# A change to a kernel

A Trainium2 kernel in raw Bass. Each change is traced through the code before it is run; then its result is given, and at the end why.

## The inputs

From the reference program:

~~~python
kernel_name = 'mk_adaln_d1_jaxref_r8_9622e4'
~~~

The reference program's inputs, by name, type and shape:

~~~text
L0_attn_input: float32 [8, 512, 128]
L0_attn_qkv: float32 [128, 3, 16, 64]
L0_attn_q_bias: float32 [16, 64]
L0_attn_positional: float32 [32, 16, 64]
L0_attn_out_kernel: float32 [1024, 128]
L0_attn_out_bias: float32 [128]
L0_ffn_Wg: float32 [128, 16]
L0_ffn_bg: float32 [16]
L0_ffn_W1: float32 [16, 128, 512]
L0_ffn_b1: float32 [16, 512]
L0_ffn_W2: float32 [16, 512, 128]
L0_ffn_b2: float32 [16, 128]
L0_c: float32 [8, 128]
L0_wmod: float32 [128, 768]
~~~

## The kernel

This version passes the check below. Parts that the changes do not touch are left out, as marked.

~~~python
from contextlib import ExitStack
import numpy as np
import concourse.bass as bass
from concourse import mybir
F32 = mybir.dt.float32
F32R = mybir.dt.float32r
BF16 = mybir.dt.bfloat16
U32 = mybir.dt.uint32
ALU = mybir.AluOpType
ACT = mybir.ActivationFunctionType
AX = mybir.AxisListType
P = 128
B, S, D = 8, 512, 128
HEADS, HD, FREQS = 16, 64, 32
PAIRS = HEADS // 2
NJ = B * PAIRS
TILES = B * S // P
QT = S // P
E, FF = 16, 512
CAP = B * S // E
NB = FF // P
ST = CAP // P
EPS = 1e-5
C_QKV = (3.0 * D * HD * HEADS) ** -0.25
C_OUT = (HEADS * HD * D) ** -0.25
NEG = -1e30
BIG = 3e38
WP = 2 * P + P
# ... lines 29 to 38 left out
V_FIRST = [(0, 0), (0, 3), (0, 1), (0, 2)]
V_OF = [(0, 0, 3)] + [(0, 1, t) for t in range(4)] + [(1, 0, t) for t in range(3)]
WALL = 3 * P + 2 * FREQS
# ... lines 42 to 44 left out
def program(nc, x_d, xt_d, wall_d, wv_d, cols_d, wo_d, bo_d, wg_d, bg_d, w1_d, w2_d, b2_d, wmod_d,
            consts_d, ktab_d, iota_d, out_d):
    ctx = ExitStack()
    with ctx:
        def sb(name, shape, dt=F32):
            return ctx.enter_context(nc.sbuf_tensor(name, shape, dt))
        def sem(name):
            return ctx.enter_context(nc.semaphore(name))
        x = sb("x", [P, TILES, D])
        modb = sb("modb", [P, B, 3, D])
        whi = sb("whi", [P, PAIRS, WP], F32R)
        wlo = sb("wlo", [P, PAIRS, WP], F32R)
        wvhi = sb("wvhi", [P, HEADS * HD], F32R)
        wvlo = sb("wvlo", [P, HEADS * HD], F32R)
        raw = sb("raw", [P, PAIRS * WALL + HEADS * HD])
        wall = raw[:, 0:PAIRS * WALL].rearrange("p (a w) -> p a w", a=PAIRS)
        wv = raw[:, PAIRS * WALL:]
# ... lines 62 to 64 left out
        consts = sb("consts", [P, 128 + 512 + 512 + 16 + 128 + TILES])
        ident = consts[:, 0:128]
# ... lines 67 to 71 left out
        smallT = sb("smallT", [P, 96])
# ... lines 73 to 76 left out
        silu = sb("silu", [P, 4, B])
        mrow = sb("mrow", [B, 3, D])
        gtmp = sb("gtmp", [P, 2, B])
        modT = sb("modT", [P, 5, B])
        stats = sb("stats", [P, 2, QT, 6])
        mom = sb("mom", [P, 2, QT, 2])
        rstd = sb("rstd", [P, 2, QT])
        vare = sb("vare", [P, 2, QT])
        mhalf = sb("mhalf", [P, QT])
        hn = sb("hn", [P, S])
        vhi = sb("vhi", [P, S], F32R)
        vlo = sb("vlo", [P, S], F32R)
# ... lines 89 to 96 left out
        h2T = sb("h2T", [P, S])
        wgc = sb("wgc", [P, B, 2 * E])
        c0 = sb("c0", [P, B, E])
        bga = sb("bga", [P, B])
        xh = sb("xh", [P, QT, D])
        xn = sb("xn", [P, QT, D])
# ... lines 103 to 110 left out
        ones16 = sb("ones16", [P, P], BF16)
        qx = sb("qx", [P, 2, S])
        qhi = sb("qhi", [P, 2, S - P], F32R)
        qlo = sb("qlo", [P, 2, S - P], F32R)
        kx = sb("kx", [P, 2, P])
        khi = sb("khi", [P, 2, S], F32R)
        klo = sb("klo", [P, 2, S], F32R)
# ... lines 118 to 142 left out
        bank = [ctx.enter_context(nc.psum_tensor(f"bank{i}", [P, 512], F32)) for i in range(8)]
        scb, trb, prb, otb, opb = bank[0:2], bank[2:4], bank[4:6], bank[6], bank[7]
        free = [*trb, *prb, *scb]
        xtb = prb[1]
        half_o = [otb, scb[1]]
        V_INTO = [opb, prb[1], trb[0], trb[1]]
# ... lines 149 to 155 stand in the diff
                 "xlh iota oneh h2h h2l lim nml tok xl0 xl1 xl2 xl3 xl4 thr w0 w1 w2 w3 w4 w5 w6 w7 w1h w1l tx xt xl hm hr ym y yi ysc0 ysc1 ysc2 ysc3").split()
# ... lines 157 to 167 left out
        def waits(eng, *pairs):
            for name, value in pairs:
                wait(eng, name, value)
# ... lines 171 to 173 left out
        def q_cols(a0, a1, h):
            return (slice(None), slice(a0, a1), slice(h * P, h * P + HD))
        def q_raw(a0, a1, h):
            return (slice(None), slice(a0, a1), slice(h * HD, (h + 1) * HD))
        def g_of(tile, a0, a1):
# ... lines 179 to 185 stand in the diff
        def one(tile, b, *rest):
            return tile[(slice(None), bass.ds(b, 1)) + rest]
# ... lines 188 to 192 left out
        def _(sp):
# ... lines 194 to 201 stand in the diff
            sp.dma_start(wv, wv_d).then_inc(s["w_v"], 16)
            sp.dma_start(wall[:, 4:PAIRS, :], wall_d[:, 4:PAIRS, :]).then_inc(s["wall2"], 16)
# ... lines 204 to 211 stand in the diff
                    .then_inc(s[f"w{slot}"], 16)
# ... lines 213 to 218 left out
            def rows_of(e):
                return xbuf.rearrange("(e t p) w -> e p t w", p=P, t=ST)[e]
            def early_rows(e):
                sp.dma_start(slots[:, e, :, 0:D], rows_of(e)[:, :, 0:D]).then_inc(s["xlh"], 16)
            def other_columns(e):
# ... lines 224 to 230 stand in the diff
                    sp.wait_ge(s["mrow"], 16)
                    sp.dma_start(modb[:, :, :, :].rearrange("p b a d -> p (b a d)"),
                                 mod_dram.rearrange("(o b) w -> o (b w)", o=1).to_broadcast([P, B * 3 * D]))\
                        .then_inc(s["modb"], 16)
                    sp.wait_ge(s["zero"], 2)
                    for q in range(4):
                        sp.dma_start(xbuf.rearrange("(p r) w -> p r w", p=P)[:, 8 * q:8 * q + 8, :],
                                     fill[:, None, :].to_broadcast([P, 8, RW])).then_inc(s["filled"], 16)
                    sp.wait_ge(s["flo"], 3)
                    sp.wait_ge(s["wlo_k"], 2)
# ... lines 241 to 247 stand in the diff
                    store(b)
# ... lines 249 to 283 left out
        def _(gp):
            def root(i, n, added=False):
                gp.wait_ge(s["pch"], 1)
                if not added:
                    gp.wait_ge(s[f"rst{i + 1}"], n)
                    gp.tensor_scalar(vare[:, i, :], mom[:, i, :, 1], EPS, None, ALU.add).then_inc(s[f"va{i + 1}"], 1)
                gp.wait_ge(s[f"va{i + 1}"], n)
                gp.tensor_tensor(rstd[:, i, :], vare[:, i, :], mhalf[:, :], ALU.pow).then_inc(s[f"rs{i + 1}"], 1)
# ... lines 292 to 307 stand in the diff
                half = n & 1
                waits(gp, ("pch", 1), ("vhi", n + 1), ("vlo", n + 1))
# ... lines 310 to 314 left out
                gp.tensor_tensor(vlo[:, :], hn[:, :], vhi[:, :], ALU.subtract).then_inc(s["vlo"], 1)
            def biased(b):
                waits(gp, ("xtl", 16 * b), ("bga", 1))
                gp.tensor_scalar(h2T[:, :], h2T[:, :], bga[:, b - 1:b], None, ALU.add).then_inc(s["xtb"], 1)
# ... lines 319 to 346 left out
            def low_q(j, h):
                waits(gp, ("pch", 1), ("qh", 2 * j + h + 1))
                gp.tensor_tensor(qlo[:, h, :], qx[:, h, P:S], qhi[:, h, :], ALU.subtract).then_inc(s["ql"], 1)
            def divide(j, par, h, *others):
                waits(gp, ("pch", 1), ("rc", 2 * j + h + 1), *others)
                for q in range(QT):
                    part = prob[:, par, h, QOFF[q]:QOFF[q] + P * (q + 1)]
                    end = gp.tensor_scalar(part, part, rsum[:, par, 4 * h + q:4 * h + q + 1], 1.0,
                                           ALU.mult, ALU.mult)
                end.then_inc(s["nm"], 1)
# ... lines 357 to 367 stand in the diff
                        if a in (5, 6):
# ... lines 369 to 387 left out
                    if not (last and a == PAIRS - 1):
                        low_q(j + 1, 0)
                    if last and a == PAIRS - 1:
# ... lines 391 to 401 stand in the diff
            modulate_last()
# ... lines 403 to 406 left out
            def expert(e, r):
                waits(gp, ("pch", 1), ("yi", e + 1))
                for t in range(ST):
                    gp.wait_ge(s["y"], ST * e + t + 1)
                    gp.indirect_dma_start(out=out_d.rearrange("b s d -> (b s) d"),
                                          out_offset=bass.IndirectOffsetOnAxis(ap=yidx[:, r, t:t + 1], axis=0),
                                          in_=ye[r][:, t, :], in_offset=None,
                                          bounds_check=B * S - 1, oob_is_err=False).then_inc(s[f"ysc{r}"], 16)
            for e in range(E):
                expert(e, e % 4)
            for r in range(4):
# ... lines 418 to 427 stand in the diff
                act.activation(g_of(whi, a0, a1), g_mm(a0, a1), ACT.Copy).then_inc(s[name], 1)
            def bias_g(a0, a1, after):
# ... lines 430 to 438 stand in the diff
            act.wait_ge(s["small"], 16)
            act.activation(silu[:, 0, :], smallT[:, 8:16], ACT.Exp, scale=-1.0).then_inc(s["e_silu"], 1)
            act.activation(qbias[0:HD, :, :], smallT[0:HD, 80:96].rearrange("p (h a) -> p h a", h=2), ACT.Copy,
                           scale=1.0 / C_QKV).then_inc(s["bias"], 1)
            act.wait_ge(s["wall0"], 16)
            act.activation(whi[:, 0, 0:2 * P].rearrange("p (h c) -> p h c", h=2)[:, :, 0:HD],
# ... lines 445 to 465 stand in the diff
                act.activation(qhi[:, h, :], qx[:, h, P:S], ACT.Copy).then_inc(s["qh"], 1)
            def evac_v(n, source, g, t):
# ... lines 468 to 484 stand in the diff
                if k == 3:
                    high_wq(4, PAIRS, 1)
# ... lines 487 to 536 left out
            def step(j, par, b, a, first, last):
                before, after = not (first and a == 0), not (last and a == PAIRS - 1)
                high_q(j, 1)
                for k in range(8):
# ... lines 541 to 564 left out
                    if k == 6 and a == 4 and not first:
                        gates(b)
                if after:
# ... lines 568 to 573 stand in the diff
            def high_wq(a0, a1, h):
# ... lines 575 to 592 stand in the diff
                act.activation(w1hi[:, r % 2, :, :], w1[:, r, :, :], ACT.Copy).then_inc(s["w1h"], 1)
# ... lines 594 to 623 left out
        def _(pe):
            def w_table(a0, a1):
                for a in range(a0, a1):
                    last = pe.matmul(g_mm(a, a + 1), wall[:, a, 2 * P:3 * P],
                                     wall[:, a, 3 * P:WALL].rearrange("p (h o f) -> p h o f", h=2, o=1)
                                     .to_broadcast([P, 2, 2, FREQS]), start=True, stop=True)
                last.then_inc(s["wg_mm"], 1)
            def b_table(a0, a1):
                for h in range(2):
                    for a in range(a0, a1):
                        for i in range(2):
                            last = pe.matmul(b_mm(a0)[i * FREQS:(i + 1) * FREQS, h, a:a + 1],
                                             wall[:, a, 3 * P + h * FREQS:3 * P + (h + 1) * FREQS],
                                             smallT[:, a:a + 1], start=True, stop=True)
                last.then_inc(s["wg_mm"], 1)
# ... lines 639 to 650 stand in the diff
                for i, m in enumerate(sections):
                    last = pe.matmul(out[:, i * B:(i + 1) * B], wmod[:, m, :], silu[:, 3, :], start=True, stop=True)
# ... lines 653 to 670 stand in the diff
                else:
                    hi, lo = (t[:, bass.ds(n & 1, 1), :].rearrange("p a s -> p (a s)") for t in (hhi, hlo))
                for i, (w, h) in enumerate(((whi, hi), (whi, lo), (wlo, hi))):
# ... lines 674 to 682 stand in the diff
                        pe.wait_ge(s["hld"], 2 * (n + 1))
                else:
                    wait(pe, "ve", ve)
                project(prb[h][:, :], a, slice(h * P, (h + 1) * P), n, "qp")
# ... lines 687 to 692 stand in the diff
                    last = pe.matmul(out[:, :], h[:, rows], w[:, cols], start=(i == 0), stop=(i == 2))
# ... lines 694 to 701 stand in the diff
                out = scb[k % 2][:, 0:P * (q + 1)]
# ... lines 703 to 783 left out
            def turn(b, first, last):
# ... lines 785 to 802 stand in the diff
                if first and m in range(1, 5):
# ... lines 804 to 817 stand in the diff
                        project_q(j + 1, n, m, 0)
                    if before and k in TURN:
                        transposes(j - 1, 1 - par, *divmod(TURN.index(k), 3))
                    if before and k == 1 and not (last and V_OF[a][0]):
# ... lines 822 to 830 stand in the diff
                        project_out(j - 2, (a - 2) % PAIRS)
                    if (a, k) == (2, 4) and not last:
                        pe.wait_ge(s["ve"], j + 4)
# ... lines 834 to 843 left out
                        first_step(k)
# ... lines 845 to 851 stand in the diff
                    if a == 2 and not last:
                        pe.wait_ge(s["hn"], b + 2)
                    if a in (1, 3, 4, 5) and not first:
                        pe.wait_ge(s[("x2", None, "le", "lge", "prx")[a - 1]], b)
# ... lines 856 to 874 stand in the diff
                              start=True, stop=True)
# ... lines 876 to 984 left out
# ... lines 985 to 997 stand in the diff
                for q in range(QT):
                    end = dve.bn_aggr(mom[:, i, q, :], stats[:, i, q, :])
                end.then_inc(s[f"rst{i + 1}"], 1)
            def add_eps(i, n):
                dve.wait_ge(s[f"rst{i + 1}"], n)
                dve.tensor_scalar(vare[:, i, :], mom[:, i, :, 1], EPS, None, ALU.add).then_inc(s[f"va{i + 1}"], 1)
            def x_of(n, q):
                return x[:, bass.ds(n * QT + q, 1), :].rearrange("p a d -> p (a d)")
            def stats1(n, tiles=range(QT)):
                for q in tiles:
                    end = stats_of(0, q, x_of(n, q))
                if q == QT - 1:
                    end.then_inc(s["st1"], 1)
                    dve.wait_ge(s["st1"], n + 1)
            def xhat1(n, tiles=range(QT)):
                dve.wait_ge(s["rs1"], n + 1)
                for q in tiles:
                    end = dve.tensor_scalar(xn[:, q, :], x_of(n, q), mom[:, 0, q, 0:1], rstd[:, 0, q:q + 1],
                                            ALU.subtract, ALU.mult)
                if q == QT - 1:
                    end.then_inc(s["xn"], 1)
# ... lines 1019 to 1028 stand in the diff
                                  ALU.subtract).then_inc(s["wlo"], 1)
            def low_g(a0, a1, source, after, name):
# ... lines 1031 to 1058 stand in the diff
                waits(dve, ("consts", 16), ("sc", 8 * j + k + 1), ("ex", 8 * j + k - 3))
                dve.tensor_tensor_reduce(out=srow[:, k % 4, 0:w], in0=scb[k % 2][:, 0:w], in1=mask[:, S - w:S],
                                         scale=-1.0, scalar=BIG, op0=ALU.add, op1=ALU.min,
# ... lines 1062 to 1066 left out
            def recip(j, par, h):
                dve.wait_ge(s["ex"], 8 * j + 4 * h + 4)
                dve.reciprocal(rsum[:, par, 4 * h:4 * h + 4], sums[:, par, 4 * h:4 * h + 4]).then_inc(s["rc"], 1)
            def evac_q(j, a, h):
                dve.wait_ge(s["qp"], 2 * j + h + 1)
# ... lines 1072 to 1079 stand in the diff
                dve.scalar_tensor_tensor(olo[:, :], otb[:, :], C_QKV * C_OUT, ohi[:, :], ALU.mult, ALU.subtract)\
# ... lines 1081 to 1186 left out
            def rows_low():
                dve.wait_ge(s["h2h"], 2)
                dve.tensor_tensor(h2lo, row[:, :, 0:D], h2hi, ALU.subtract).then_inc(s["h2l"], 1)
# ... lines 1190 to 1196 stand in the diff
                        dve.tensor_tensor(spread(scaled[:, half * B * E:(half + 1) * B * E]),
# ... lines 1198 to 1207 left out
                dve.tensor_scalar(bga[:, :], modT[:, 4, :], bo[:, 0:1], None, ALU.mult).then_inc(s["bga"], 1)
            def modulation(i):
                if i == 0:
                    dve.wait_ge(s["mev"], 1)
                    dve.tensor_copy(upper16[:, :], upper).then_inc(s["zero"], 1)
# ... lines 1213 to 1219 left out
                else:
                    link(dve.tensor_scalar(size, size, 0.25, None, ALU.max))
# ... lines 1222 to 1236 stand in the diff
                if (a, k) == (1, 3):
# ... lines 1238 to 1262 left out
            def step(j, par, b, a, first, last):
                before, after = not (first and a == 0), not (last and a == PAIRS - 1)
                for k in range(8):
# ... lines 1266 to 1272 left out
                    if k == KLO:
# ... lines 1274 to 1285 stand in the diff
                            evac_q(j + 1, (a + 1) % PAIRS, 0)
# ... lines 1287 to 1299 left out
            def low_wo():
# ... lines 1301 to 1324 stand in the diff
                dve.wait_ge(s["w1h"], e + 1)
# ... lines 1326 to 1329 left out
            def divide_last():
                dve.wait_ge(s["rc"], 2 * NJ)
                for q in range(QT):
                    part = prob[:, 1, 1, QOFF[q]:QOFF[q] + P * (q + 1)]
                    end = dve.tensor_scalar(part, part, rsum[:, 1, 4 + q:5 + q], None, ALU.mult)
# ... lines 1335 to 1409 left out
    consts = np.concatenate([np.eye(P), causal, qtab, desc, upper, token], axis=1)
# ... lines 1411 to 1418 left out
    wall = np.concatenate([q, k, q.transpose(2, 1, 0), post.reshape(P, PAIRS, 2 * FREQS)], axis=2)
    qb = i["L0_attn_q_bias"].reshape(PAIRS, 2, HD)
    heads = np.zeros((P, 2, PAIRS), np.float32)
# ... lines 1422 to 1436 left out
    consts, ktab, iota = host_constants()
# ... lines 1438 to 1446 left out
~~~

## The check

Each version is built for the chip and then run in the instruction-level simulator with its race detector on. The run must end, and the outputs must be finite and agree with the reference within bounds. A version can fail by a data race, a semaphore race, a deadlock, NaN or inf, wrong values, a read of memory that it has not written, or a refusal by the build. The simulator fills memory that was never written with NaN and refuses most reads of bytes that still belong to an earlier tile.

## Change 1, to the kernel above

~~~diff
--- before.py
+++ after.py
@@ -149,7 +149,7 @@
         xbuf = nc.dram_tensor("xbuf", [E * CAP, RW], F32).ap()
         mod_dram = nc.dram_tensor("mod_rows", [B, 3 * D], F32).ap()
         names = ("ident consts open small wall0 wall1 wall2 w_v ktab kxt wlq x0 x1 wmod wmodb misc b2 wo zero "
-                 "e_silu silu wg_mm bias xtl xtb bga scr csum wgc fhi flo whi wlo wlo_k mod_mm modT mev mrow modb gates "
+                 "e_silu silu wg_mm bias klt x0b xr st0 rst0 va0 rs0 xn0 t_x0 hn0 vh0 ql0 kx0 whp modR xtl xtb bga scr csum wgc fhi flo whi wlo wlo_k mod_mm modT mev mrow modb gates "
                  "st1 st2 rst1 rs1 xn t_x hn vhi vlo hld wv qh ql kl kt wos ol x2t t_a t_s nmr "
                  "sc tt ex rc nm tr evA evB pv oe qp qe kp ke vp ve op "
                  "dch pch va1 va2 x2 rst2 rs2 xh h2a h2 lt le lg lge lm lex oh gate gg pre prx idx scat filled x2st "
@@ -179,7 +179,7 @@
             return tile[:, a0:a1, 0:2 * P].rearrange("p a (h c) -> p a h c", h=2)[:, :, :, HD:P]
         def g_mm(a0, a1):
             i = a0 // 4
-            into = scb[1] if a0 == 0 else trb[i]
+            into = (scb[1] if a0 == 0 else trb[0], opb)[i]
             return into[:, (a0 - 4 * i) * P:(a1 - 4 * i) * P].rearrange("p (a h w) -> p a h w", h=2, w=HD)
         def b_mm(a0):
             return (prb[1] if a0 == 0 else otb)[HD:P, 480:496].rearrange("p (h a) -> p h a", h=2)
@@ -194,8 +194,8 @@
             sp.dma_start(x[:, 0:2, :], x_d[:, 0:2, :]).then_inc(s["x0"], 16)
             sp.dma_start(smallT[:, :], cols_d).then_inc(s["small"], 16)
             sp.dma_start(ident, consts_d[:, 0:128]).then_inc(s["ident"], 16)
+            sp.dma_start(consts[:, 512:], consts_d[:, 128:]).then_inc(s["consts"], 16)
             sp.dma_start(h2T[HD:P, :], ktab_d).then_inc(s["ktab"], 16)
-            sp.dma_start(consts[:, 512:], consts_d[:, 128:]).then_inc(s["consts"], 16)
             for h in range(2):
                 sp.dma_start(kx[HD:P, h, :], ktab_d[:, 0:P]).then_inc(s["kxt"], 16)
             sp.dma_start(wall[:, 1:4, :], wall_d[:, 1:4, :]).then_inc(s["wall1"], 16)
@@ -204,8 +204,9 @@
             sp.dma_start(bo[:, :], bo_d.rearrange("(p a) -> p a", a=1)).then_inc(s["misc"], 16)
             sp.dma_start(wg[:, :], wg_d).then_inc(s["misc"], 16)
             sp.dma_start(bg[:, :], bg_d.rearrange("(a n) -> a n", a=1).to_broadcast([P, E])).then_inc(s["misc"], 16)
-            sp.dma_start(x[:, QT:TILES, :], x_d[:, QT:TILES, :]).then_inc(s["x1"], 16)
+            sp.dma_start(x[:, QT:2 * QT, :], x_d[:, QT:2 * QT, :]).then_inc(s["x1"], 16)
             sp.dma_start(wo[:, :, :], wo_d).then_inc(s["wo"], 16)
+            sp.dma_start(x[:, 2 * QT:TILES, :], x_d[:, 2 * QT:TILES, :]).then_inc(s["xr"], 16)
             out_v = out_d.rearrange("b (t p) d -> p b t d", p=P)
             def load_w1(e, slot):
                 sp.dma_start(w1[:, slot, :, :], w1_d[e].rearrange("p (n d) -> p n d", n=NB))\
@@ -224,7 +225,7 @@
                 sp.dma_start(slots[:, e, :, D:RW], rows_of(e)[:, :, D:RW]).then_inc(s[f"xl{e}"], 16)
             def turn(b, first, last):
                 if first:
-                    sp.wait_ge(s["kt"], 4)
+                    sp.wait_ge(s["klt"], 2)
                     xt_of(0)
                     sp.wait_ge(s["gates"], 2)
                     sp.dma_start(mod_dram, mrow[:, :, :].rearrange("p a d -> p (a d)")).then_inc(s["mrow"], 16)
@@ -241,7 +242,8 @@
                     sp.wait_ge(s["wlo"], 4)
                     sp.wait_ge(s["wlq"], 2)
                     sp.wait_ge(s["wv"], 2)
-                    sp.wait_ge(s["wg_mm"], 5)
+                    sp.wait_ge(s["wg_mm"], 6)
+                    sp.wait_ge(s["vp"], 5)
                     for e in range(8):
                         load_w1(e, e)
                 else:
@@ -292,16 +294,32 @@
             gp.memset(mhalf[:, :], -0.5).then_inc(s["pch"], 1)
             gp.wait_ge(s["pch"], 1)
             gp.memset(consts[:, 128:512], 0.0).then_inc(s["open"], 1)
-            root(0, 1, True)
+            gp.wait_ge(s["va0"], 1)
+            gp.tensor_tensor(rstd[:, 0, 2:QT], vare[:, 0, 2:QT], mhalf[:, 2:QT], ALU.pow).then_inc(s["rs0"], 1)
+            gp.wait_ge(s["va1"], 1)
+            gp.tensor_tensor(rstd[:, 0, 0:2], vare[:, 0, 0:2], mhalf[:, 0:2], ALU.pow).then_inc(s["rs1"], 1)
+            heads = lambda t: t[:, 0, 0:2 * P].rearrange("p (h c) -> p h c", h=2)[:, :, 0:HD]
+            gp.wait_ge(s["fhi"], 1)
+            gp.tensor_tensor(heads(wlo), wall[:, 0, 0:P].rearrange("p (h d) -> p h d", h=2), heads(whi),
+                             ALU.subtract).then_inc(s["flo"], 1)
+            gp.wait_ge(s["fhi"], 2)
+            gp.tensor_tensor(wlo[:, 0, 2 * P:3 * P], wall[:, 0, P:2 * P], whi[:, 0, 2 * P:3 * P], ALU.subtract)\
+                .then_inc(s["flo"], 1)
+            def high_w(a0, a1):
+                for h in range(2):
+                    gp.tensor_copy(whi[q_cols(a0, a1, h)], wall[q_raw(a0, a1, h)]).then_inc(s["whp"], 1)
+                gp.tensor_copy(whi[:, a0:a1, 2 * P:3 * P], wall[:, a0:a1, P:2 * P]).then_inc(s["whp"], 1)
             def low_wq(a0, a1, h, after):
-                gp.wait_ge(s["whi"], after)
+                gp.wait_ge(s["whp"], after)
                 gp.tensor_tensor(wlo[q_cols(a0, a1, h)], wall[q_raw(a0, a1, h)], whi[q_cols(a0, a1, h)],
                                  ALU.subtract).then_inc(s["wlq"], 1)
-            def low_wv():
+            def split_wv():
+                gp.wait_ge(s["w_v"], 16)
+                gp.tensor_copy(wvhi[:, :], wv).then_inc(s["wv"], 1)
                 gp.wait_ge(s["wv"], 1)
                 gp.tensor_tensor(wvlo[:, :], wv, wvhi[:, :], ALU.subtract).then_inc(s["wv"], 1)
-            def low_wk(a0, a1, after):
-                gp.wait_ge(s["whi"], after)
+            def low_wk(a0, a1, name, after):
+                gp.wait_ge(s[name], after)
                 gp.tensor_tensor(wlo[:, a0:a1, 2 * P:3 * P], wall[:, a0:a1, P:2 * P], whi[:, a0:a1, 2 * P:3 * P],
                                  ALU.subtract).then_inc(s["wlo_k"], 1)
             def copy(n, i):
@@ -357,11 +375,14 @@
             def turn(b, first, last):
                 for a in range(PAIRS):
                     j = 8 * b + a
-                    low_q(j, 1)
+                    if j > 0:
+                        low_q(j, 1)
+                    if first and a == 1:
+                        split_wv()
                     if first and a in (1, 2):
                         copy(0, a - 1)
                     if first and a == 3:
-                        low_wk(4, PAIRS, 8)
+                        low_wk(4, PAIRS, "whi", 5)
                     if not last:
                         if a == 1:
                             root(0, b + 2)
@@ -391,11 +412,17 @@
                         gp.wait_ge(s["scat"], 64 * b)
                     else:
                         divide(j, a % 2, 1, *([("scat", 64 * b)] if a == 7 and not first else []))
+            gp.wait_ge(s["kt"], 2)
+            gp.tensor_tensor(klo[HD:P, 1, :], h2T[HD:P, :], khi[HD:P, 1, :], ALU.subtract).then_inc(s["klt"], 1)
+            waits(gp, ("pch", 1), ("qh", 1))
+            gp.tensor_tensor(qlo[:, 0, 0:2 * P], qx[:, 0, P:3 * P], qhi[:, 0, 0:2 * P], ALU.subtract)\
+                .then_inc(s["ql"], 1)
+            gp.wait_ge(s["wall1"], 16)
+            high_w(1, 4)
+            low_q(0, 1)
             low_wq(1, 4, 0, 1)
             low_wq(1, 4, 1, 2)
-            low_q(0, 0)
-            low_wk(1, 4, 3)
-            low_wv()
+            low_wk(1, 4, "whp", 3)
             batches(turn)
             gp.drain()
             root(1, B, True)
@@ -418,10 +445,10 @@
                 gp.wait_ge(s[f"ysc{r}"], 16 * ST * E // 4)
         @block.scalar
         def _(act):
-            act.dma_start(x[:, 2:QT, :], x_d[:, 2:QT, :]).then_inc(s["x0"], 16)
-            act.dma_start(wall[:, 0:1, :], wall_d[:, 0:1, :]).then_inc(s["wall0"], 16)
+            act.dma_start(x[:, 2:QT, :], x_d[:, 2:QT, :]).then_inc(s["x0b"], 16)
             wmod_v = wmod_d.rearrange("p (a b) -> p a b", a=6)
             act.dma_start(wmod[:, 0:2, :], wmod_v[:, 0:2, :]).then_inc(s["wmod"], 16)
+            act.dma_start(wall[:, 0:1, :], wall_d[:, 0:1, :]).then_inc(s["wall0"], 16)
             act.dma_start(wmod[:, 2:6, :], wmod_v[:, 2:6, :]).then_inc(s["wmodb"], 16)
             def high_g(a0, a1, after, name):
                 act.wait_ge(s["wg_mm"], after)
@@ -430,9 +457,6 @@
                 act.wait_ge(s["wg_mm"], after)
                 act.activation(qbias[HD:P, :, a0:a1],
                                b_mm(a0)[:, :, a0:a1], ACT.Copy, scale=1.0 / C_QKV).then_inc(s["bias"], 1)
-            def high_wv():
-                act.wait_ge(s["w_v"], 16)
-                act.activation(wvhi[:, :], wv, ACT.Copy).then_inc(s["wv"], 1)
             def high_wo():
                 act.wait_ge(s["wo"], 16)
                 act.activation(wohi[:, :, :], wo, ACT.Copy).then_inc(s["wos"], 1)
@@ -445,21 +469,33 @@
                            wall[:, 0, 0:P].rearrange("p (h d) -> p h d", h=2), ACT.Copy).then_inc(s["fhi"], 1)
             act.activation(whi[:, 0, 2 * P:3 * P], wall[:, 0, P:2 * P], ACT.Copy).then_inc(s["fhi"], 1)
             high_g(0, 1, 1, "fhi")
-            bias_g(0, 1, 2)
-            def normed(n, source=xtb):
+            act.wait_ge(s["mod_mm"], 1)
+            act.activation(modT[:, 0, :], bank[0][:, 0:B], ACT.Copy).then_inc(s["modT"], 1)
+            act.activation(modT[:, 1, :], bank[0][:, B:2 * B], ACT.Copy, bias=1.0).then_inc(s["modT"], 1)
+            def first_high():
+                act.wait_ge(s["t_x0"], 1)
+                act.wait_ge(s["modT"], 2)
+                act.activation(vhi[:, 2 * P:S], opb[:, 2 * P:S], ACT.Identity, bias=modT[:, 0, 0:1],
+                               scale=modT[:, 1, 0:1]).then_inc(s["vh0"], 1)
+                act.wait_ge(s["hn0"], 1)
+                act.activation(vhi[:, 0:2 * P], prb[0][:, 0:2 * P], ACT.Identity, bias=modT[:, 0, 0:1],
+                               scale=modT[:, 1, 0:1]).then_inc(s["vhi"], 1)
+            def normed(n):
                 act.wait_ge(s["t_x"], n + 1)
                 wait(act, "vlo", n)
-                act.activation(hn[:, :], source[:, :], ACT.Identity, bias=modT[:, 0, bass.ds(n, 1)],
+                if n == 1:
+                    act.wait_ge(s["vp"], 5)
+                act.activation(hn[:, :], xtb[:, :], ACT.Identity, bias=modT[:, 0, bass.ds(n, 1)],
                                scale=modT[:, 1, bass.ds(n, 1)]).then_inc(s["hn"], 1)
             def high(n):
                 act.wait_ge(s["hn"], n + 1)
                 wait(act, "vp", 8 * n)
                 wait(act, "hld", 2 * n)
                 act.activation(vhi[:, :], hn[:, :], ACT.Copy).then_inc(s["vhi"], 1)
-            def evac_k(j, h):
+            def evac_k(j, h, source=prb[0]):
                 act.wait_ge(s["kp"], j + 1)
-                act.activation(khi[0:HD, h, :], prb[0][h * HD:(h + 1) * HD, :], ACT.Copy, scale=C_QKV)
-                act.activation(kx[0:HD, h, :], prb[0][h * HD:(h + 1) * HD, 0:P], ACT.Copy, scale=C_QKV)\
+                act.activation(khi[0:HD, h, :], source[h * HD:(h + 1) * HD, :], ACT.Copy, scale=C_QKV)
+                act.activation(kx[0:HD, h, :], source[h * HD:(h + 1) * HD, 0:P], ACT.Copy, scale=C_QKV)\
                     .then_inc(s["ke"], 1)
             def high_q(j, h):
                 act.wait_ge(s["qe"], 2 * j + h + 1)
@@ -468,17 +504,21 @@
                 act.wait_ge(s["vp"], n)
                 act.activation(v[:, g, t, :], source[:, :], ACT.Copy).then_inc(s["ve"], 1)
             def first_step(k):
+                if k == 1:
+                    high_g(1, 4, 3, "whi")
                 if k == 2:
-                    bias_g(1, PAIRS, 4)
-                if k == 3:
-                    high_g(4, PAIRS, 5, "whi")
-                if k == 4:
-                    act.wait_ge(s["wall2"], 16)
+                    bias_g(1, 4, 4)
                 if k >= 4:
                     evac_v(k - 3, V_INTO[k - 4], *V_FIRST[k - 4])
             def second_step(k):
                 if k == 1:
                     high_wo()
+                if k == 3:
+                    high_g(4, PAIRS, 5, "whi")
+                if k == 4:
+                    bias_g(4, PAIRS, 6)
+                if k == 5:
+                    act.wait_ge(s["wall2"], 16)
             def third_step(k):
                 if k == 2:
                     high_wq(4, PAIRS, 0)
@@ -568,6 +608,8 @@
                     evac_k(j + 1, 1)
                 if before:
                     evac_o(j - 1)
+            first_high()
+            bias_g(0, 1, 2)
             act.wait_ge(s["ktab"], 16)
             for h in range(2):
                 act.activation(khi[HD:P, h, :], h2T[HD:P, :], ACT.Copy).then_inc(s["kt"], 1)
@@ -575,18 +617,12 @@
                 act.activation(whi[q_cols(a0, a1, h)], wall[q_raw(a0, a1, h)], ACT.Copy).then_inc(s["whi"], 1)
             def high_wk(a0, a1):
                 act.activation(whi[:, a0:a1, 2 * P:3 * P], wall[:, a0:a1, P:2 * P], ACT.Copy).then_inc(s["whi"], 1)
-            act.wait_ge(s["modT"], 2)
-            normed(0, opb)
-            high(0)
-            act.wait_ge(s["wall1"], 16)
-            high_wq(1, 4, 0)
-            high_wq(1, 4, 1)
-            high_wk(1, 4)
-            high_wv()
+            act.wait_ge(s["kp"], 1)
+            act.wait_ge(s["kxt"], 32)
+            act.activation(khi[0:HD, 0, :], opb[0:HD, :], ACT.Copy, scale=C_QKV).then_inc(s["ke"], 1)
             high_q(0, 0)
-            evac_k(0, 0)
-            evac_k(0, 1)
-            high_g(1, 4, 3, "whi")
+            act.activation(kx[0:HD, 0, :], opb[0:HD, 0:P], ACT.Copy, scale=C_QKV).then_inc(s["kx0"], 1)
+            evac_k(0, 1, opb)
             batches(turn)
             def high_w1(r, landed):
                 act.wait_ge(s[f"w{r}"], landed)
@@ -639,12 +675,14 @@
             def idle(n, into=prb[0]):
                 for _ in range(n):
                     pe.matmul(into[:, 0:P], ones16[:, :], ones16[:, :], start=True, stop=True)
-            pe.wait_ge(s["zero"], 2)
-            idle(36)
+            def idle_wide(n):
+                for _ in range(n):
+                    pe.matmul(prb[0][:, :].rearrange("p (t c) -> p t c", t=QT), ones16[:, :],
+                              ones16[:, None, :].to_broadcast([P, QT, P]), start=True, stop=True)
+            pe.wait_ge(s["zero"], 1)
+            idle_wide(10)
             pe.wait_ge(s["wall0"], 16)
             w_table(0, 1)
-            pe.wait_ge(s["small"], 16)
-            b_table(0, 1)
             pe.wait_ge(s["silu"], 1)
             pe.wait_ge(s["wmod"], 16)
             def mod_table(out, *sections):
@@ -653,18 +691,46 @@
                 last.then_inc(s["mod_mm"], 1)
             mod_table(bank[0], 0, 1)
             pe.wait_ge(s["ident"], 16)
-            idle(20)
-            def turn_x(n, out=xtb):
+            def turn_x(n):
                 pe.wait_ge(s["xn"], n + 1)
                 for q in range(QT):
-                    last = pe.transpose(out[:, q * P:(q + 1) * P], xn[:, q, :], ident)
+                    last = pe.transpose(xtb[:, q * P:(q + 1) * P], xn[:, q, :], ident)
                 last.then_inc(s["t_x"], 1)
-            turn_x(0, opb)
+            pe.wait_ge(s["xn0"], 1)
+            for q in (2, 3):
+                last = pe.transpose(opb[:, q * P:(q + 1) * P], xn[:, q, :], ident)
+            last.then_inc(s["t_x0"], 1)
+            pe.wait_ge(s["xn"], 1)
+            for q in (0, 1):
+                last = pe.transpose(prb[0][:, q * P:(q + 1) * P], xn[:, q, :], ident)
+            last.then_inc(s["t_x"], 1)
+            pe.wait_ge(s["small"], 16)
+            b_table(0, 1)
+            idle(4, trb[0])
+            def first_products():
+                k_of = lambda w, x_, i: pe.matmul(opb[:, :], w[:, 0, 2 * P:3 * P], x_, start=(i == 0), stop=(i == 2))
+                q_of = lambda h, w, x_, i: pe.matmul(prb[h][:, :], w[:, 0, h * P:(h + 1) * P], x_,
+                                                     start=(i == 0), stop=(i == 2))
+                pe.wait_ge(s["fhi"], 3)
+                pe.wait_ge(s["flo"], 3)
+                pe.wait_ge(s["hn"], 1)
+                pe.wait_ge(s["vhi"], 1)
+                k_of(whi, vhi[:, :], 0)
+                k_of(wlo, vhi[:, :], 1)
+                q_of(0, whi, vhi[:, :], 0)
+                pe.wait_ge(s["vlo"], 1)
+                k_of(whi, vlo[:, :], 2).then_inc(s["kp"], 1)
+                q_of(0, wlo, vhi[:, :], 1)
+                q_of(0, whi, vlo[:, :], 2).then_inc(s["qp"], 1)
+                pe.wait_ge(s["bias"], 2)
+                q_of(1, whi, vhi[:, :], 0)
+                q_of(1, wlo, vhi[:, :], 1)
+                q_of(1, whi, vlo[:, :], 2).then_inc(s["qp"], 1)
+            first_products()
             pe.wait_ge(s["wmodb"], 16)
             mod_table(trb[1], 3, 4, 2)
             pe.matmul(otb[0:B, 0:3 * D], silu[:, 3, :], wmod[:, 3:6, :].rearrange("p a d -> p (a d)"),
                       start=True, stop=True).then_inc(s["mod_mm"], 1)
-            idle(8)
             def project(out, a, cols, n, name):
                 if n is None:
                     hi, lo = vhi[:, :], vlo[:, :]
@@ -674,9 +740,7 @@
                     last = pe.matmul(out, w[:, a, cols], h, start=(i == 0), stop=(i == 2))
                 last.then_inc(s[name], 1)
             def project_q(j, n, a, h, ve=0):
-                if n is None and j == 0:
-                    pe.wait_ge(s["vlo"], 1)
-                elif h == 0:
+                if h == 0:
                     if j > 1:
                         pe.wait_ge(s["kl"], 2 * j)
                     if n is not None and (a == 0 or j == 5):
@@ -687,6 +751,9 @@
             def project_k(j, n, a):
                 pe.wait_ge(s["qe"], 2 * j + 1)
                 project(prb[0][:, :], a, slice(2 * P, 3 * P), n, "kp")
+            def plain_v(out, g, t):
+                pe.matmul(out[:, :], hn[:, t * P:(t + 1) * P], wv[:, g * S:(g + 1) * S], start=True, stop=True)\
+                    .then_inc(s["vp"], 1)
             def project_v(out, g, t):
                 cols, rows = slice(g * S, (g + 1) * S), slice(t * P, (t + 1) * P)
                 for i, (h, w) in enumerate(((vhi, wvhi), (vhi, wvlo), (vlo, wvhi))):
@@ -694,8 +761,13 @@
                 last.then_inc(s["vp"], 1)
             def scores(j, k):
                 h, q = k // QT, ORDER[k % QT]
+                if j == 0 and k == 0:
+                    pe.wait_ge(s["ql0"], 1)
+                elif k % QT == 0 or (j == 0 and k == 1):
+                    pe.wait_ge(s["ql"], 2 * j + h + 1)
+                if j == 0 and k == 3:
+                    pe.wait_ge(s["kx0"], 1)
                 if k % QT == 0:
-                    pe.wait_ge(s["ql"], 2 * j + h + 1)
                     if k == 0 or j in (0, NJ - 1):
                         pe.wait_ge(s["kl"], 2 * j + h + 1)
                 wait(pe, "tt", 8 * j + k - 1)
@@ -785,18 +857,27 @@
                 for a in range(PAIRS):
                     step(8 * b + a, a % 2, b, a, first, last)
             def first_step(k):
-                if k == 2:
-                    pe.wait_ge(s["modT"], 3)
-                    w_table(4, PAIRS)
+                if k == 0:
+                    pe.wait_ge(s["wall1"], 16)
+                    w_table(1, 4)
+                if k == 1:
+                    b_table(1, 4)
                 if k == 4:
-                    pe.wait_ge(s["wv"], 2)
+                    pe.wait_ge(s["w_v"], 16)
                 if k == 5:
                     pe.wait_ge(s["qe"], 2)
                 if k == 7:
-                    pe.wait_ge(s["whi"], 5)
-                    pe.wait_ge(s["wlo"], 2)
+                    pe.wait_ge(s["modR"], 1)
                 if k >= 4:
-                    project_v(V_INTO[k - 4], *V_FIRST[k - 4])
+                    plain_v(V_INTO[k - 4], *V_FIRST[k - 4])
+            def second_step(k):
+                if k == 1:
+                    pe.wait_ge(s["wall2"], 16)
+                    pe.wait_ge(s["ve"], 1)
+                    w_table(4, PAIRS)
+                if k == 2:
+                    pe.wait_ge(s["bias"], 3)
+                    b_table(4, PAIRS)
             def step(j, par, b, a, first, last):
                 before, after = not (first and a == 0), not (last and a == PAIRS - 1)
                 n, m = (b, a + 1) if a + 1 < PAIRS else (b + 1, 0)
@@ -804,14 +885,14 @@
                     n = None
                 for k in range(8):
                     if k == 4 and a == 3 and first:
-                        pe.wait_ge(s["whi"], 8)
+                        pe.wait_ge(s["whi"], 5)
                         pe.wait_ge(s["wlo"], 4)
                         pe.wait_ge(s["wlo_k"], 2)
                     if k == 4 and before and after:
                         project_q(j + 1, n, m, 0)
                     scores(j, k)
                     if k == 4 and a == 0 and first:
-                        pe.wait_ge(s["whi"], 4)
+                        pe.wait_ge(s["whi"], 1)
                         pe.wait_ge(s["wlo"], 1)
                         pe.wait_ge(s["wlq"], 2)
                         pe.wait_ge(s["wlo_k"], 1)
@@ -822,9 +903,17 @@
                         pe.wait_ge(s["qe"], 2 * j + 2)
                         if a == 5:
                             pe.wait_ge(s["vlo"], b + 2)
-                        project_v(prb[1], *V_OF[a][1:])
+                        if first and a == 2:
+                            pe.wait_ge(s["wv"], 2)
+                        if first and a == 1:
+                            plain_v(prb[1], *V_OF[a][1:])
+                        else:
+                            project_v(prb[1], *V_OF[a][1:])
+                    if first and a == 1:
+                        second_step(k)
                     if first and (a, k) == (2, 2):
                         pe.wait_ge(s["wos"], 2)
+                        pe.wait_ge(s["wlo"], 2)
                     if k == 2 and not (first and a < 2):
                         if a == 2 and not first:
                             pe.wait_ge(s["x2t"], b)
@@ -845,7 +934,7 @@
                     if first and (a, k) == (1, 7):
                         pe.wait_ge(s["misc"], 48)
                         pe.wait_ge(s["mev"], 1)
-                        pe.wait_ge(s["bias"], 3)
+                        pe.wait_ge(s["bias"], 4)
                     if k == 7 and before:
                         weighted(j - 1, (a - 1) % PAIRS, 8 * b + 4 * ((a - 1) // 4) + 4)
                 if after:
@@ -856,19 +945,8 @@
                     if first and a == 5:
                         pe.wait_ge(s["wgc"], 2)
                     project_q(j + 1, n, m, 1, 8 * B if last and V_OF[a][0] else j + 4 if before else 2)
-            pe.wait_ge(s["fhi"], 3)
-            pe.wait_ge(s["flo"], 3)
-            project_q(0, None, 0, 0)
-            project_q(0, None, 0, 1)
-            project_k(0, None, 0)
-            pe.wait_ge(s["wall1"], 16)
-            w_table(1, 4)
-            pe.wait_ge(s["wall2"], 16)
-            b_table(1, PAIRS)
-            pe.wait_ge(s["hn"], 1)
-            idle(6, opb)
             pe.wait_ge(s["kxt"], 32)
-            pe.wait_ge(s["kt"], 4)
+            pe.wait_ge(s["klt"], 2)
             def fill_in(n):
                 for _ in range(n):
                     pe.matmul(prb[0][:, :], wohi[:, 0, :], wohi[:, 0:4, :].rearrange("p a d -> p (a d)"),
@@ -985,13 +1063,9 @@
         @block.vector
         def _(dve):
             link = Chain(dve, s["dch"])
+            dve.memset(ones16[:, :], 1.0).then_inc(s["zero"], 1)
             link(dve.memset(fill[:, :], 0.0))
             dve.memset(fill[:, RW - 1:RW], float(NOWHERE)).then_inc(s["zero"], 1)
-            dve.memset(ones16[:, :], 1.0).then_inc(s["zero"], 1)
-            dve.wait_ge(s["e_silu"], 1)
-            link(dve.tensor_scalar(silu[:, 1, :], silu[:, 0, :], 1.0, None, ALU.add))
-            link(dve.reciprocal(silu[:, 2, :], silu[:, 1, :]))
-            dve.tensor_tensor(silu[:, 3, :], silu[:, 2, :], smallT[:, 8:16], ALU.mult).then_inc(s["silu"], 1)
             def stats_of(i, q, source):
                 return dve.bn_stats(stats[:, i, q, :], source)
             def aggregate(i, n):
@@ -1019,10 +1093,30 @@
             def low(n):
                 dve.wait_ge(s["vhi"], n + 1)
                 dve.tensor_tensor(vlo[:, :], hn[:, :], vhi[:, :], ALU.subtract).then_inc(s["vlo"], 1)
-            dve.wait_ge(s["x0"], 32)
-            stats1(0)
-            aggregate(0, 1)
-            add_eps(0, 1)
+            def first_stats(q0, landed, done, moments, ready):
+                dve.wait_ge(s[landed], 16)
+                for q in (q0, q0 + 1):
+                    end = stats_of(0, q, x_of(0, q))
+                end.then_inc(s[done], 1)
+                dve.wait_ge(s[done], 1)
+                for q in (q0, q0 + 1):
+                    end = dve.bn_aggr(mom[:, 0, q, :], stats[:, 0, q, :])
+                end.then_inc(s[moments], 1)
+                dve.wait_ge(s[moments], 1)
+                dve.tensor_scalar(vare[:, 0, q0:q0 + 2], mom[:, 0, q0:q0 + 2, 1], EPS, None, ALU.add)\
+                    .then_inc(s[ready], 1)
+            def first_xhat(q0, ready, done):
+                dve.wait_ge(s[ready], 1)
+                for q in (q0, q0 + 1):
+                    end = dve.tensor_scalar(xn[:, q, :], x_of(0, q), mom[:, 0, q, 0:1], rstd[:, 0, q:q + 1],
+                                            ALU.subtract, ALU.mult)
+                end.then_inc(s[done], 1)
+            first_stats(2, "x0b", "st0", "rst0", "va0")
+            first_stats(0, "x0", "st1", "rst1", "va1")
+            dve.wait_ge(s["e_silu"], 1)
+            link(dve.tensor_scalar(silu[:, 1, :], silu[:, 0, :], 1.0, None, ALU.add))
+            link(dve.reciprocal(silu[:, 2, :], silu[:, 1, :]))
+            dve.tensor_tensor(silu[:, 3, :], silu[:, 2, :], smallT[:, 8:16], ALU.mult).then_inc(s["silu"], 1)
             def low_wq(a0, a1, h, after):
                 dve.wait_ge(s["whi"], after)
                 dve.tensor_tensor(wlo[q_cols(a0, a1, h)], wall[q_raw(a0, a1, h)], whi[q_cols(a0, a1, h)],
@@ -1031,28 +1125,25 @@
                 dve.wait_ge(s[source], after)
                 dve.tensor_tensor(g_of(wlo, a0, a1), g_mm(a0, a1), g_of(whi, a0, a1), ALU.subtract)\
                     .then_inc(s[name], 1)
-            dve.wait_ge(s["fhi"], 1)
-            heads = lambda t: t[:, 0, 0:2 * P].rearrange("p (h c) -> p h c", h=2)[:, :, 0:HD]
-            dve.tensor_tensor(heads(wlo), wall[:, 0, 0:P].rearrange("p (h d) -> p h d", h=2), heads(whi),
-                              ALU.subtract).then_inc(s["flo"], 1)
-            dve.wait_ge(s["fhi"], 2)
-            dve.tensor_tensor(wlo[:, 0, 2 * P:3 * P], wall[:, 0, P:2 * P], whi[:, 0, 2 * P:3 * P], ALU.subtract)\
-                .then_inc(s["flo"], 1)
-            xhat1(0)
-            dve.wait_ge(s["mod_mm"], 1)
-            dve.tensor_copy(modT[:, 0, :], bank[0][:, 0:B]).then_inc(s["modT"], 1)
-            dve.tensor_scalar(modT[:, 1, :], bank[0][:, B:2 * B], 1.0, None, ALU.add).then_inc(s["modT"], 1)
+            first_xhat(2, "rs0", "xn0")
+            first_xhat(0, "rs1", "xn")
             low_g(0, 1, "fhi", 3, "flo")
-            def low_table():
-                dve.wait_ge(s["kt"], 2)
-                dve.tensor_tensor(klo[HD:P, :, :], h2T[HD:P, None, :].to_broadcast([HD, 2, S]), khi[HD:P, :, :],
-                                  ALU.subtract).then_inc(s["kt"], 2)
-            low_table()
+            dve.wait_ge(s["modT"], 2)
+            dve.wait_ge(s["t_x"], 1)
+            dve.tensor_scalar(hn[:, 0:2 * P], prb[0][:, 0:2 * P], modT[:, 1, 0:1], modT[:, 0, 0:1], ALU.mult, ALU.add)\
+                .then_inc(s["hn0"], 1)
+            dve.wait_ge(s["vh0"], 1)
+            dve.tensor_scalar(hn[:, 2 * P:S], opb[:, 2 * P:S], modT[:, 1, 0:1], modT[:, 0, 0:1], ALU.mult, ALU.add)\
+                .then_inc(s["hn"], 1)
+            dve.wait_ge(s["hn"], 1)
             low(0)
-            dve.wait_ge(s["mod_mm"], 2)
-            link(dve.tensor_copy(modT[:, 2, :], trb[1][:, 0:B]))
-            link(dve.tensor_scalar(modT[:, 3, :], trb[1][:, B:2 * B], 1.0, None, ALU.add))
-            dve.tensor_copy(modT[:, 4, :], trb[1][:, 2 * B:3 * B]).then_inc(s["modT"], 1)
+            dve.wait_ge(s["kt"], 1)
+            dve.tensor_tensor(klo[HD:P, 0, :], h2T[HD:P, :], khi[HD:P, 0, :], ALU.subtract).then_inc(s["klt"], 1)
+            def late_columns():
+                dve.wait_ge(s["mod_mm"], 2)
+                dve.tensor_copy(modT[:, 2, :], trb[1][:, 0:B])
+                dve.tensor_scalar(modT[:, 3, :], trb[1][:, B:2 * B], 1.0, None, ALU.add)
+                dve.tensor_copy(modT[:, 4, :], trb[1][:, 2 * B:3 * B]).then_inc(s["modR"], 1)
             def scores(j, par, k):
                 q = ORDER[k % QT]
                 w = P * (q + 1)
@@ -1072,8 +1163,9 @@
                 dve.scalar_tensor_tensor(qx[:, h, :], prb[h][:, :], qbias[:, h, a:a + 1], qtab,
                                          ALU.add, ALU.mult).then_inc(s["qe"], 1)
             def low_k(j, h):
+                source = opb if j == 0 else prb[0]
                 dve.wait_ge(s["ke"], 2 * j + h + 1)
-                dve.scalar_tensor_tensor(klo[0:HD, h, :], prb[0][h * HD:(h + 1) * HD, :], C_QKV, khi[0:HD, h, :],
+                dve.scalar_tensor_tensor(klo[0:HD, h, :], source[h * HD:(h + 1) * HD, :], C_QKV, khi[0:HD, h, :],
                                          ALU.mult, ALU.subtract).then_inc(s["kl"], 1)
             def low_o(j):
                 dve.wait_ge(s["oe"], j + 1)
@@ -1190,7 +1282,7 @@
             def gate_weights(i):
                 spread = lambda t: t.rearrange("p (b e) -> p b e", e=E)
                 if i == 0:
-                    dve.wait_ge(s["modT"], 3)
+                    dve.wait_ge(s["modR"], 1)
                     dve.memset(ones32, 1.0).then_inc(s["scr"], 1)
                     dve.memset(wgc[:, :, E:2 * E], 0.0).then_inc(s["scr"], 1)
                     for half, m in ((0, 3), (1, 2)):
@@ -1222,15 +1314,21 @@
                     dve.scalar_tensor_tensor(g_, sign, -1.0, size, ALU.add, ALU.mult).then_inc(s["gates"], 1)
             def before_attention(n, a, k):
                 if n == 1:
-                    if (a, k) == (1, 0):
+                    if (a, k) == (0, 6):
                         dve.wait_ge(s["x1"], 16)
-                        stats1(1)
+                    if (a, k) in ((0, 6), (0, 7)):
+                        stats1(1, range(2 * k - 12, 2 * k - 10))
+                    if (a, k) == (0, 7):
                         aggregate(0, 2)
-                else:
-                    if (a, k) in ((0, 2), (0, 3)):
-                        stats1(n, range(2 * k - 4, 2 * k - 2))
-                    if (a, k) == (0, 5):
-                        aggregate(0, n + 1)
+                    if (a, k) in ((2, 0), (2, 1)):
+                        xhat1(1, range(2 * k, 2 * k + 2))
+                    return
+                if n == 2 and (a, k) == (0, 2):
+                    dve.wait_ge(s["xr"], 16)
+                if (a, k) in ((0, 2), (0, 3)):
+                    stats1(n, range(2 * k - 4, 2 * k - 2))
+                if (a, k) == (0, 5):
+                    aggregate(0, n + 1)
                 if (a, k) in ((1, 5), (1, 6)):
                     xhat1(n, range(2 * k - 10, 2 * k - 8))
             def after_attention(b, a, k):
@@ -1274,12 +1372,15 @@
                         low_k(j, 1)
                     if not before:
                         first_step(k)
-                    if first and (a, k) == (1, 1):
-                        rows_of()
                     if first and (a, k) == (1, 3):
                         low_wo()
+                    if first and (a, k) == (1, 5):
+                        low_g(4, PAIRS, "whi", 2, "wlo")
+                    if first and (a, k) == (1, 7):
+                        dve.wait_ge(s["misc"], 48)
+                        dve.wait_ge(s["bias"], 4)
                     if first and (a, k) in ((3, 0), (3, 1)):
-                        low_wq(4, PAIRS, k, k + 6)
+                        low_wq(4, PAIRS, k, k + 3)
                     if k == 4:
                         recip(j, par, 0)
                         if after and not before:
@@ -1301,24 +1402,29 @@
                 dve.wait_ge(s["wos"], 1)
                 dve.tensor_tensor(wolo[:, :, :], wo, wohi[:, :, :], ALU.subtract).then_inc(s["wos"], 1)
             def first_step(k):
+                if k == 0:
+                    late_columns()
+                if k == 1:
+                    low_g(1, 4, "whi", 1, "wlo")
                 if k == 4:
                     dve.wait_ge(s["bias"], 3)
+                if k == 5:
+                    rows_of()
                 if k == 6:
                     dve.tensor_scalar(base[:, :], desc, -float(CAP), float(E * CAP), ALU.mult, ALU.add)\
                         .then_inc(s["zero"], 1)
-                if k == 5:
-                    low_g(4, PAIRS, "whi", 5, "wlo")
             def rows_of():
-                dve.wait_ge(s["misc"], 48)
                 dve.wait_ge(s["mod_mm"], 3)
                 dve.tensor_copy(mrow[:, :, :].rearrange("p a d -> p (a d)"), otb[0:B, 0:3 * D]).then_inc(s["mev"], 1)
             dve.wait_ge(s["consts"], 16)
             dve.wait_ge(s["open"], 1)
             dve.wait_ge(s["bias"], 2)
             evac_q(0, 0, 0)
+            low_k(0, 0)
+            dve.wait_ge(s["qh"], 1)
+            dve.tensor_tensor(qlo[:, 0, 2 * P:S - P], qx[:, 0, 3 * P:S], qhi[:, 0, 2 * P:S - P], ALU.subtract)\
+                .then_inc(s["ql0"], 1)
             evac_q(0, 0, 1)
-            low_k(0, 0)
-            low_g(1, 4, "whi", 4, "wlo")
             batches(turn)
             def low_w1(e, par):
                 slot = e % 8
~~~

### Trace

1. Hunks in order.
- Names: new semaphores klt, x0b, xr, st0, rst0, va0, rs0, xn0, t_x0, hn0, vh0, ql0, kx0, whp, modR.
- g_mm: group 4..8 moves from trb[1] to opb, bank 7.
- SP: consts before ktab; x split into x1 and xr; xt_of(0) waits klt 2; w1 loads wait wg_mm 6, vp 5.
- GpSimd: split root, pair-0 low parts, high_w (whp), split_wv (wv), klo head 1 (klt), part of qlo.
- ACT: x0b load, modT copies out of bank 0, first_high, k evacuation from opb, moved high_g and bias_g.
- PE: idle_wide, transposes into opb and prb[0], first_products, plain_v, second_step, new waits.
- DVE: first_stats, first_xhat, hn halves, klo head 0, late_columns (modR), rows_of moved, low_k from opb.

2. Banks: scb 0,1; trb 2,3; prb 4,5; otb 6; opb 7. V_INTO is 7, 5, 2, 3.

3. Does PE overwrite prb[0] while ACT reads it? PE waits hn 1 and vhi 1 before `k_of` and `q_of(0, ...)`. vhi 1 comes from ACT's read of `prb[0][:, 0:2 * P]`; DVE's read gives hn0, which ACT waits on first. DVE's opb read waits vh0 and gives hn 1. Banks 4 and 7 pass PE, one reader, the other reader, PE.

4. Bank 7 after the k projection. ACT waits kp 1, writes khi head 0 (ke 1), then high_q(0,0), then reads `opb[0:HD, 0:P]` into kx (kx0 1), then evac_k(0,1,opb) reads opb[64:128] (ke 2). DVE low_k(0,0) waits ke 1 only and reads `opb[0:HD, :]`. Two engines then read bank 7, partitions 0..63, and nothing printed orders them: high_q(0,0) waits qe 1, which DVE raises just before low_k(0,0). The Trainium skill, PSUM — Partial Sum Buffer, says two different engines on one bank and quadrant collide, read against read included. ACT runs a 384-column qhi copy first while DVE reads 512 columns; DVE's next wait is qh 1, after low_k. The ACT kx read has no wait on kl 1. This is an unordered pair of PSUM accesses in one bank and quadrant.

5. In the old evac_k, ke rose on the second activation, after both reads, so low_k followed both. The new head-0 code raises ke on the first read, which removes that order. For head 1, ke 2 rises on the last read, and low_k(0,1) waits ke 2: closed.

6. Next writer of bank 7: plain_v(V_INTO[0]) at k=4 waits only w_v 16 in first_step. Earlier waits: scores(0,3) waits kx0 1; scores(0,4) waits kl 2 since j is 0. kl 2 follows low_k(0,1). Whether first_step(4) follows scores(0,4) depends on line 843; the call sits below scores in the loop body, so kl 2 covers it.

7. w_table(4,8) writes bank 7 at a=1, k=1 after ve 1, the evacuation of V_INTO[0]. wg_mm counts: w(0,1) 1, b(0,1) 2, w(1,4) 3, b(1,4) 4, w(4,8) 5, b(4,8) 6. ACT waits 1, 2, 3, 4, 5, 6 agree. whi: high_g(1,4) 1, high_g(4,8) 2, high_wq 3 and 4, high_wk 5; DVE low_wq waits 3 and 4, GpSimd low_wk 5. wlo: 1, 2, 3, 4. project_out at (2,2) waits wlo 2 before reusing opb. Consistent.

8. Bank 2: idle(4, trb[0]), then w_table(1,4) into trb[0] columns 128..512. plain_v(V_INTO[2]) at k=6 overwrites it; project_q at k=4 waited whi 1 and wlo 1, covering both readers. Bank 3: mod_table(trb[1]) then late_columns; plain_v at k=7 waits modR 1.

9. Bank 6. PE writes otb[0:8, 0:384] (mod_mm 3). b_table(1,4) writes otb[64:128, 480:496] at a=0, k=1; ACT reads it (bias 3); DVE rows_of at k=5 follows its wait bias 3 at k=4. b_table(4,8) at a=1, k=2 waits bias 3, not mev. rows_of reads quadrant 0, the table writes quadrants 2 and 3. PE scores(1,2) waits tt 9, raised by DVE after its k=5 work of step 0, and DVE instructions follow queue order. Closed through tt.

10. Bank 0: ACT reads mod_table output, giving modT 2; DVE waits modT 2 before hn, and PE's scores follow hn 1. Bank 1: g_mm(0,1) read by ACT (fhi 3) then DVE (flo), PE waits both. Bank 5: b_mm(0) read by bias_g(0,1); q_of(1) waits bias 2.

11. Semaphores with two raisers. flo: GpSimd 2, DVE 1; waiters ask 3, the full count. klt: DVE 1, GpSimd 1; waiters ask 2. kt: ACT only now, 1 and 2. hn: DVE 1, then ACT normed(1). ql: GpSimd only; 1 is the partial head 0, 2 is low_q(0,1), and turn skips j=0. wv: GpSimd 1, 2. fhi: ACT in order. zero: DVE ones16 first, PE waits 1, SP waits 2 for fill. rs1, va1, st1, rst1 each reach 1 in the prologue as later counts expect.

12. qlo split. scores(0,0) waits ql0, the DVE columns 256..384; k=1 waits ql 1. ORDER is left out; the kx0 wait at k=3 and ql0 at k=0 suggest q=3 first, which is not tested here.

13. hn reuse. plain_v reads hn: vp 1..4 at a=0, vp 5 at a=1, k=1. normed(1) waits vp 5. plain_v also reads wv in raw; the w1 loads wait vp 5. GpSimd copy(0, ...) of vhi and vlo is gated by vlo waits printed earlier.

14. Deadlock. PE a=0,k=4 waits wlq 2 and wlo_k 1. GpSimd reaches these after low_q(0,1), which needs qh 2 from high_q(0,1) at the start of ACT's step 0, needing qe 2 from DVE's prologue. DVE low_g(1,4) at k=1 needs whi 1, from ACT k=1, needing wg_mm 3 from PE k=0. ACT k=1 needs only tt from DVE k up to 1, issued before first_step(1). PE prologue klt 2 needs kt 2, after first_high and bias_g(0,1); b_table(0,1) precedes first_products. No cycle found.

15. Operands. GpSimd touches SBUF only; tensor_copy from `wall` and `wv` into F32R tiles is new, while tensor_tensor into them is printed already. `ACT.Copy, bias=1.0` carries an immediate bias; the Trainium skill allows immediates. vhi via Identity and hn via mult-add may round differently, and vlo takes up the difference.

16. x: tiles 4..8 gated by x1 for n=1, tiles 8..32 by xr at n=2. xhat1(1) at a=2 waits rs1 2 from root(0,2) at a=1; PE's wait hn 2 comes after a=2, fed by turn_x(1), whose position is left out.

17. Weighing. Counts and bank handoffs close, except step 4: ACT's `kx[0:HD, 0, :]` copy from `opb[0:HD, 0:P]` and DVE's low_k(0,0) read of `opb[0:HD, :]` share bank 7 and quadrants 0 and 1 with no semaphore between them on any schedule. It occurs in the prologue, ahead of the untested items of steps 12 and 16. The forecast is a PSUM bank conflict; a pass remains possible if read against read goes unflagged.

Verdict before the run: it fails with a data race (chance of passing: 36 in 100).

### Result

The version failed with a data race.

~~~text
RaceCondition: Serialization hazard (Pool instruction with Q7 core 4 reading SBUF partitions 64-79 then Pool instruction with Q7 core 0 reading SBUF partitions 64-79): the earlier instruction is Pool instruction #11 and engine Pool is only synchronized with Pool instructions through #9 when the current instruction issues; two Q7 cores both reading, or both writing, the same 16 SBUF partitions at the same time can corrupt data and hang the Pool engine (seen on trn2 hardware). Make the Pool engine wait for the earlier instruction's completion before it issues the current one.
Earlier instruction:
I-211 :  PL TensorTensor wait:S[s_fhi]>=2 out=[dt.float32r@wlo_set+256:[[3072, 128], [1, 128]]] in=[dt.float32@raw_set+128:[[4608, 128], [1, 128]], dt.float32r@whi_set+256:[[3072, 128], [1, 128]]] op=AluOpType.subtract  update:S[s_flo]++1
Current instruction:
I-213 :  PL TensorTensor wait:S[s_kt]>=2 out=[dt.float32r@klo_set+66048:[[1024, 64], [1, 512]]] in=[dt.float32@h2T_set+32768:[[512, 64], [1, 512]], dt.float32r@khi_set+66048:[[1024, 64], [1, 512]]] op=AluOpType.subtract  update:S[s_klt]++1
~~~

## Trying a fix

The message sets I-211, Pool #11, the second `flo` subtraction over 128 partitions, against I-213, the new `klo[HD:P, 1, :]` subtraction. Cores count from the operand's start partition, so partitions 64-79 belong to core 4 in I-211 and core 0 in I-213. The added `gp.wait_ge(s["kt"], 2)` proves only Pool work through #9. GpSimd must wait for `flo` 3: two increments are its own and one is DVE's, so only the full count proves #11. The next `qlo` subtraction spans 128 partitions again: core 4 follows core 0, and `qh` 1 does not prove I-213. It needs `klt` 2, also a full count. The separate unordered bank-7 reads of step 4 are mended too, by making ACT's `kx` copy wait for `kl` 1.

~~~diff
--- before.py
+++ after.py
@@ -413,6 +413,8 @@
                     else:
                         divide(j, a % 2, 1, *([("scat", 64 * b)] if a == 7 and not first else []))
+            gp.wait_ge(s["flo"], 3)
             gp.wait_ge(s["kt"], 2)
             gp.tensor_tensor(klo[HD:P, 1, :], h2T[HD:P, :], khi[HD:P, 1, :], ALU.subtract).then_inc(s["klt"], 1)
+            gp.wait_ge(s["klt"], 2)
             waits(gp, ("pch", 1), ("qh", 1))
             gp.tensor_tensor(qlo[:, 0, 0:2 * P], qx[:, 0, P:3 * P], qhi[:, 0, 0:2 * P], ALU.subtract)\
@@ -622,4 +624,5 @@
             act.activation(khi[0:HD, 0, :], opb[0:HD, :], ACT.Copy, scale=C_QKV).then_inc(s["ke"], 1)
             high_q(0, 0)
+            act.wait_ge(s["kl"], 1)
             act.activation(kx[0:HD, 0, :], opb[0:HD, 0:P], ACT.Copy, scale=C_QKV).then_inc(s["kx0"], 1)
             evac_k(0, 1, opb)
~~~

Full counts of `flo` and `klt` place both 128-partition neighbours outside the shifted-core instruction. DVE reaches its `flo` and `klt` increments without needing the waiting Pool work. DVE also raises `kl` 1 before its wait for `qh` 1, and ACT issues that `qh` before the new wait, so no cycle appears. The remaining risk is a second fault in the large reordering, such as the left-out ORDER or the `hn` and `vhi` handoffs; a pass is likelier than not. Chance of passing: 72 in 100.

The patched version passed the check.

The run confirms that the patch cures the Pool fault; on a chip it was not run. The DVE shares of `flo` and `klt` already precede `kt` 2 and `qh` 1, so the full counts add only the Pool order. What is given up is the overlap of those Pool instructions, and of ACT's `kx` copy with `low_k(0, 0)`. No run tested the `klt` and `kl` waits alone, so neither is proven necessary to pass.

## Why change 1 failed

The deciding rule comes from the message: two Q7 cores may not both read, or both write, the same 16 partitions at once, even where the instructions share no tensor. The kernel above ran these subtractions on VectorE, outside this rule. The Trainium skill, GPSIMD Engine Reference, agrees that consecutive Pool instructions are no barrier between cores. On trn2 such overlap has been seen to corrupt data and hang the engine; whether these two meet depends on timing.

The trace in hindsight. The outcome was reached by a wrong cause. Step 4 decided it, on the `opb` reads of ACT and low_k(0,0). The printed waits do leave that pair open, but the run stopped on the GpSimd pair. The patched version orders the bank 7 reads as well, so whether the checker flags them was not shown. The miss lies in step 15: "GpSimd touches SBUF only" never examined `klo[HD:P, 1, :]` against its GpSimd neighbours, and step 11 only counted `klt`. Steps 6, 7 (the high_wk call), 12, 14 and 16 rested in part on left-out lines. The build accepted the operands of step 15, and the pass shows no deadlock in the patched version.

To carry over. When an instruction moves onto GpSimd, count the Q7 cores of each operand from its start partition, for it and for every GpSimd instruction that may still be in flight with it. Where two different cores would both read, or both write, the same 16 partitions, make the later instruction wait for the completion of the earlier one, even where they share no tensor.
